# A change to a kernel

A Trainium2 kernel in raw Bass. Each change is traced through the code before it is run; then its result is given, and at the end why.

## The inputs

From the reference program:

~~~python
kernel_name = 'mk_vit_tower_cls_d2_tok_img768_r4_66144b'
~~~

The reference program's inputs, by name, type and shape:

~~~text
x: float32 [32, 3, 64, 64]
cls_tok: float32 [1, 1, 192]
L0_tok_W: float32 [192, 768]
L0_tok_b: float32 [192]
L0_attn_w_qkv: float32 [192, 576]
L0_attn_b_qkv: float32 [576]
L0_attn_w_l: float32 [12, 12]
L0_attn_b_l: float32 [12]
L0_attn_w_w: float32 [12, 12]
L0_attn_b_w: float32 [12]
L0_attn_w_proj: float32 [192, 192]
L0_attn_b_proj: float32 [192]
L0_ffn_norm_scale: float32 [192]
L0_ffn_gate_w: float32 [16, 192]
L0_ffn_gate_b: float32 [16]
L0_ffn_mlp1_w: float32 [16, 768, 192]
L0_ffn_mlp1_b: float32 [16, 768]
L0_ffn_mlp2_w: float32 [16, 192, 384]
L0_ffn_mlp2_b: float32 [16, 192]
L1_attn_Wb: float32 [192, 192]
L1_attn_bb: float32 [192]
L1_attn_Wd: float32 [192, 1]
L1_attn_bd: float32 [1]
L1_attn_Wi: float32 [192, 192]
L1_attn_bi: float32 [192]
L1_attn_gamma: float32 [192]
L1_attn_beta: float32 [192]
L1_ffn_router_w: float32 [192, 8]
L1_ffn_wi: float32 [8, 192, 768]
L1_ffn_wo: float32 [8, 768, 192]
~~~

## The kernel

This version passes the check below. Parts that the changes do not touch are left out, as marked.

~~~python
# ... lines 1 to 3 stand in the diff
F32 = mybir.dt.float32
F32R = mybir.dt.float32r
ALU = mybir.AluOpType
ACT = mybir.ActivationFunctionType
AX_X = mybir.AxisListType.X
IMAGES, PATCHES, DIM = 32, 16, 192
SEQ = PATCHES + 1
TOKENS = IMAGES * SEQ
IMG_TILE = 7
TILE = IMG_TILE * SEQ
NTILES = -(-IMAGES // IMG_TILE)
TILE_IMGS = [min(IMG_TILE, IMAGES - IMG_TILE * i) for i in range(NTILES)]
ROWS = [n * SEQ for n in TILE_IMGS]
HALF = TOKENS // 2
KA, KB = 128, DIM - 128
PIX = 768
PIXC = PIX // 128
HEADS, HDIM = 12, 16
HG = HEADS // 2
HROWS = HG * SEQ
HD = HG * HDIM
E0, F0, TOPK = 16, 384, 4
E1, F1 = 8, 768
C0, C1 = F0 // 128, F1 // 128
W1C = 768
W2C0, W2C1 = C0 * DIM, C1 * DIM
NBLK = DIM // 3
LIMIT = 7.0
# ... lines 32 to 36 left out
def layout(blocks):
    at, out = 0, {}
# ... lines 39 to 51 left out
def build(nc, xp, tokw, rows, pk1, pk2, w0, w1, out):
    ctx = ExitStack()
    with ctx:
        def sb(name, shape, dt=F32, stack=ctx):
            return stack.enter_context(nc.sbuf_tensor(name, shape, dt))
        def sem(name):
            return ctx.enter_context(nc.semaphore(name))
        pk2_sb = sb("pk2_sb", [128, PK2_COLS])
        rows_sb = sb("rows_sb", [16, RW_COLS])
        ident = sb("ident", [128, 128])
# ... lines 62 to 76 left out
        gexp = sb("gexp", [128, NTILES, E0])
        top8 = sb("top8", [128, NTILES, 8])
        above = sb("above", [128, NTILES, E0])
        equal = sb("equal", [128, NTILES, E0])
        same = [sb(f"same{k}", [128, NTILES, E0]) for k in range(2)]
        count = sb("count", [128, NTILES])
        comb = sb("comb", [128, NTILES, E0])
# ... lines 84 to 90 stand in the diff
        xb_hi = sb("xb_hi", [128, TOKENS], F32R)
        xb_hl = sb("xb_hl", [128, TOKENS], F32R)
        raw1 = [sb(f"raw1_{k}", [128, 2 * W1C]) for k in range(2)]
        raw2 = [sb(f"raw2_{k}", [128, W2C1]) for k in range(2)]
        w1_hi = [sb(f"w1_hi{k}", [128, 2 * W1C], F32R) for k in range(2)]
        w1_lo = [sb(f"w1_lo{k}", [128, 2 * W1C], F32R) for k in range(2)]
# ... lines 97 to 133 left out
        prod = sb("prod", [128, 3, 4, IMAGES // 2], stack=scan)
        hz = sb("hz", [128, 3, TOKENS], stack=scan)
        scan.close()
        hid_hi = [sb(f"hid_hi{k}", [128, C1, TOKENS], F32R) for k in range(2)]
        hid_lo = [sb(f"hid_lo{k}", [128, C1, TOKENS], F32R) for k in range(2)]
# ... lines 139 to 147 stand in the diff
            return pk1_sb[0:r, a:a + n]
        def p2(name, r=128):
            a, n = PK2[name]
            return pk2_sb[0:r, a:a + n]
        def rw(name, r=1):
            a, n = RW[name]
            return rows_sb[0:r, a:a + n]
        def tile_cols(i):
            return slice(TILE * i, TILE * i + ROWS[i])
# ... lines 157 to 166 left out
        smax_ready, lg_shift, exp_ready, ssum_ready, srec_ready, prob_ready = (
            sem(n) for n in ("smax_ready", "lg_shift", "exp_ready", "ssum_ready", "srec_ready", "prob_ready"))
        wmix_ready, mix_mm, abd_ready, proj_mm, h1_ready = (
            sem(n) for n in ("wmix_ready", "mix_mm", "abd_ready", "proj_mm", "h1_ready"))
        ssq_ready, rms_sd, rms_rs, t_ready = (sem(n) for n in ("ssq_ready", "rms_sd", "rms_rs", "t_ready"))
        xhi = [sem(f"xhi{k}") for k in range(2)]
        xlo = [sem(f"xlo{k}") for k in range(2)]
        xhl = [sem(f"xhl{k}") for k in range(2)]
# ... lines 175 to 185 stand in the diff
        scan_step = [sem(f"scan_step{k}") for k in range(2)]
        base2_ready, hz_act, hz_dve, ht_mm, ht_ready, h3_ready = (
# ... lines 188 to 208 stand in the diff
        @block.sync
        def _(sp):
            sp.dma_start(tokw_sb[:], tokw.rearrange("p (c d) -> p c d", d=DIM)).then_inc(tokw_in, 16)
            for i in range(NTILES):
                cols = slice(PIXC * TILE * i, PIXC * (TILE * i + ROWS[i]))
                sp.dma_start(xp_sb[:, cols], xp[:, cols]).then_inc(xp_in[i], 16)
            sp.dma_start(pk1_sb[:], pk1).then_inc(pk1_in, 16)
            sp.dma_start(rows_sb[:], rows).then_inc(rows_in, 16)
# ... lines 217 to 222 left out
            def load2(layer, dram, e, k):
                n = layer["W2"]
                sp.dma_start(raw2[k][:, 0:n], dram[bass.ds(e, 1), :, 2 * W1C:2 * W1C + n].rearrange("a p c -> (a p) c"))\
                  .then_inc(layer["s"]["raw2"][k], 16)
            for n, layer in enumerate(LAYERS):
                s = layer["s"]
                for k in range(2):
                    if n:
                        sp.wait_ge(LAYERS[0]["s"]["w1_hi"], 2 * (E0 - 1 + k))
                        sp.wait_ge(LAYERS[0]["s"]["w1_lo"], 2 * (E0 - 1 + k))
# ... lines 233 to 239 stand in the diff
                        sp.wait_ge(s["w1_hi"], 4 * i + 2 * k + 2)
# ... lines 241 to 247 stand in the diff
                sp.dma_start(out[tile_cols(i), :], h[0:ROWS[i], i, :]).then_inc(stored, 16)
            sp.wait_ge(stored, 16 * NTILES)
        @block.scalar
        def _(act):
            act.dma_start(ident[:], pk1[:, 0:128]).then_inc(ident_in, 16)
# ... lines 253 to 270 left out
            def split_w1(layer, e, k, pair, reused):
                s = layer["s"]
                act.wait_ge(s["raw1"][k], 16 * pair + 16)
                if reused:
                    act.wait_ge(s["up"], 6 * e - 6)
                for a in (0, W1C):
                    act.activation(w1_hi[k][:, a:a + W1C], raw1[k][:, a:a + W1C], ACT.Copy).then_inc(s["w1_hi"], 1)
            def split_w2(layer, e, k, pair, reused):
                s = layer["s"]
                act.wait_ge(s["raw2"][k], 16 * pair + 16)
                if reused:
                    act.wait_ge(s["down"], NTILES * e - NTILES)
                act.activation(w2_hi[k][:, 0:layer["W2"]], raw2[k][:, 0:layer["W2"]], ACT.Copy).then_inc(s["w2_hi"], 1)
# ... lines 284 to 298 left out
            def mixed_out(n):
                act.wait_ge(lg_mm, n + 1)
                at = QUARTERS[n]
                act.activation(lg[0:HROWS, at, :], ps[0:HROWS, 4 + at, 0:HALF], ACT.Identity,
                               bias=p1("bl")[0:HROWS, at // 2:at // 2 + 1]).then_inc(lg_ready, 1)
# ... lines 304 to 319 left out
            split_w1(LAYERS[0], 1, 1, 0, False)
            evac_transposed(1, 0)
            act.wait_ge(ssq_ready, 4)
            act.wait_ge(cleared, CLEARED)
            act.activation(roots[:], squares[:], ACT.Sqrt, bias=eps_col).then_inc(rms_sd, 1)
            evac_transposed(2, 0, 128)
            split_x(0, 2)
# ... lines 327 to 372 stand in the diff
                bank, a = 2 * (n // 2) + half, 64 * (n % 2)
                act.wait_ge(wall_mm, bank + 1)
                return act.activation(dst, ps[a:a + 64, bank, 0:HALF], func, bias=p2("ball")[a:a + 64, n:n + 1])
            for c in range(3):
                wall_out(ACT.Identity, bvec[0:64, c, :], c, 0).then_inc(bvec_ready, 1)
# ... lines 378 to 385 left out
            for half in range(2):
                for c in range(2):
                    bank, a, o = 4 + half, 64 * c, 64 * half
                    act.wait_ge(wall_mm, bank + 1)
                    act.activation(rmat[o:o + 64, :, c, 3, :].rearrange("p t b -> p b t"),
                                   ps[a:a + 64, bank, 0:HALF].rearrange(halves, t=SEQ), ACT.Identity,
                                   bias=p2("ball")[a:a + 64, 4 + c:5 + c]).then_inc(inj_ready, 1)
# ... lines 393 to 411 left out
            def period1(p, k, pair, age, has_up, has_next):
                layer, s = LAYERS[1], moe[1]
                for j in range(C1 if has_up else 0):
                    act.wait_ge(s["up"], 6 * p + j + 1)
                    if j == 0 and age > 1:
                        act.wait_ge(s["down"], NTILES * p - NTILES)
                    slot = 2 * (j % 3)
                    act.activation(hid_hi[k][:, j, :].rearrange("p (a b) -> p a b", a=2), ps[:, slot:slot + 2, 0:HALF],
                                   ACT.Relu).then_inc(s["hid_hi"], 1)
                    if age == 0 and j == 2:
                        exps(1, E1)
                if has_next:
                    split_w1(layer, p + 2, k, pair + 1, True)
                if has_up:
                    split_w2(layer, p, k, pair, age > 1)
            periods(act, E1, period1)
        @block.gpsimd
        def _(pool):
# ... lines 430 to 450 left out
            def make_period(layer):
                def period(p, k, pair, age, has_up, has_next):
                    if has_next:
                        low_w1(layer, p + 2, k, pair + 1, True)
                    if has_up:
                        low_w2(layer, p, k, pair, age > 1)
                return period
            pool.wait_ge(pk1_in, 16)
            pool.wait_ge(ln[0]["xn"], NTILES)
            for i, r in enumerate(ROWS):
                pool.tensor_tensor(h[0:r, i, :], h[0:r, i, :], p1("bp", r), ALU.add).then_inc(hb_ready, 1)
            low_w1(LAYERS[0], 0, 0, 0, False)
            low_w1(LAYERS[0], 1, 1, 0, False)
# ... lines 464 to 470 stand in the diff
            for i, r in enumerate(ROWS):
                pool.tensor_tensor(h[0:r, i, :], h[0:r, i, :], xn[0:r, i, :], ALU.add).then_inc(hx_ready, 1)
                pool.wait_ge(hx_ready, NTILES + 2 + i)
                pool.tensor_tensor(h[0:r, i, :], h[0:r, i, :], p2("beta", r), ALU.add).then_inc(base2_ready, 1)
            pool.wait_ge(rot_step, DQ_STEP)
            pool.wait_ge(sin_ready, 2)
            pool.tensor_tensor(wq[:], dq[:], cos_h[:].unsqueeze(1).to_broadcast([128, 3, HALF]), ALU.mult)\
# ... lines 478 to 482 left out
        def _(dve):
# ... lines 484 to 491 left out
            def layer_norm(k, src, ready):
                s = ln[k]
                row_stats(k, src, ready)
                dve.wait_ge(s["sd"], 1)
                dve.reciprocal(rstd[:], sd[:]).then_inc(s["step"], 1)
                dve.wait_ge(s["step"], NTILES + 1)
                for i, r in enumerate(ROWS):
                    dve.tensor_scalar(xn[0:r, i, :], src[0:r, i, :], mv[0:r, i, 0:1], rstd[0:r, i:i + 1], ALU.subtract,
                                      ALU.mult).then_inc(s["xn"], 1)
# ... lines 501 to 510 left out
            def router(k, E, top, on_probs):
# ... lines 512 to 517 left out
                over = [128, NTILES, E]
                key = x if on_probs else g
                bound = top8[:, :, top - 1:top].to_broadcast(over)
                def each(v):
                    return v.unsqueeze(2).to_broadcast(over)
                def normalize(v):
                    step(dve.tensor_reduce(gsum[:], v, AX_X, ALU.add))
# ... lines 525 to 531 stand in the diff
                            dve.tensor_tensor(gl[0:m, tiles, 0:E], bank[0:m, tiles, :], p2("gb", m).unsqueeze(1)
                                              .to_broadcast([m, tiles.stop - tiles.start, E]), ALU.add).then_inc(s["step"], 1)
                        else:
                            dve.tensor_copy(gl[0:m, tiles, 0:E], bank[0:m, tiles, :]).then_inc(s["step"], 1)
                    dve.wait_ge(s["step"], n[0])
                    step(dve.tensor_reduce(gmax[:], g, AX_X, ALU.max))
                    dve.tensor_tensor(x, g, each(gmax[:]), ALU.subtract).then_inc(s["shift"], 1)
# ... lines 539 to 552 left out
                def places(d0, d1):
                    d = d0
                    while d < d1:
                        turn = (d.bit_length() - 1) % 2
                        a, b = same[turn], same[1 - turn]
                        dve.tensor_copy(b[:, :, 0:d], a[:, :, 0:d]).then_inc(s["step"], 1)
                        n[0] += 1
                        step(dve.tensor_tensor(b[:, :, d:E], a[:, :, d:E], a[:, :, 0:E - d], ALU.add))
                        d *= 2
                def weights():
# ... lines 563 to 568 left out
                    last = dve.tensor_tensor(c, place, x, ALU.mult)
# ... lines 570 to 659 left out
            for i, r in enumerate(ROWS):
                dve.wait_ge(ln[1]["xn"], i + 1)
                dve.scalar_tensor_tensor(xw[0:r, i, :], xn[0:r, i, :], rroots[0:r, 1, i:i + 1], p2("scale", r), ALU.mult,
                                         ALU.mult)\
                   .then_inc(t_ready, 1)
            b1v = b1x[:].rearrange("p (e j) -> p e j", j=6)
            p2b = p2("b1").rearrange("p (e j) -> p e j", j=6)
            dve.tensor_copy(b1v[:, :, 0:C0], p2b[:, :, 0:C0]).then_inc(b1_ready, 1)
# ... lines 668 to 752 stand in the diff
                n[0] += 1
                ins.then_inc(rot_step, 1)
            def step(ins):
                part(ins)
                dve.wait_ge(rot_step, n[0])
            part(dve.memset(hs[:, :, 3, :], 1.0))
            for c in range(3):
                bank, a = 2 * (c // 2) + 1, 64 * (c % 2)
# ... lines 761 to 833 left out
            for i, r in enumerate(ROWS):
                dve.wait_ge(t_ready, NTILES + i + 1)
                dve.scalar_tensor_tensor(h[0:r, i, :], xw[0:r, i, :], rstd[0:r, i:i + 1], h[0:r, i, :], ALU.mult, ALU.add)\
                   .then_inc(h3_ready, 1)
# ... lines 838 to 843 stand in the diff
                for j in range(C1):
                    if has_up:
                        dve.wait_ge(s["hid_hi"], C1 * p + j + 1)
                        if j == 0 and age > 1:
                            dve.wait_ge(s["down"], NTILES * p - NTILES)
                        slot = 2 * (j % 3)
                        dve.scalar_tensor_tensor(hid_lo[k][:, j, :].rearrange("p (a b) -> p a b", a=2),
                                                 ps[:, slot:slot + 2, 0:HALF], 0.0,
                                                 hid_hi[k][:, j, :].bitcast(F32).rearrange("p (a b) -> p a b", a=2),
                                                 ALU.max, ALU.subtract).then_inc(s["hid_lo"], 1)
                        if age == 0 and j == 1:
                            logits()
                        elif age == 0 and j == 3:
                            probs()
                        elif age == 0 and j == 5:
                            largest()
                        elif age == 1 and j == 2:
                            places(1, E1)
                        elif age == 1 and j == 5:
                            weights()
                            dve.wait_ge(rt[1]["comb"], 1)
                if age:
                    for i in range(NTILES):
                        add_expert(s, p, k, i, age)
            periods(dve, E1, period1)
        @block.tensor
        def _(pe):
            def transposes(k, src, ready, b0, twice):
                for i, r in enumerate(ROWS):
# ... lines 873 to 876 left out
                    ins = pe.transpose(ps[0:KB, b, c:c + r], src[0:r, i, 128:DIM], ident[0:r, 0:r])
                    if twice:
                        ins = pe.matmul(ps[KB:128, b, c:c + r], src[0:r, i, 128:DIM], ident[0:r, 0:r], start=True,
# ... lines 880 to 884 left out
            def group(dst, pairs):
                for n, (a, b) in enumerate(pairs):
                    ins = pe.matmul(dst, a, b, start=(n == 0), stop=(n == len(pairs) - 1), skip_group_check=True)
                return ins
# ... lines 889 to 953 left out
            def attend(i):
                r = ROWS[i]
                pe.wait_ge(abd_ready, i + 1)
                for q in range(HEADS // 2):
                    at = 32 * (q % 4)
                    b, c = (q // 4, 128 * i) if i < 4 else (2, 128 * (q // 4))
                    ins = group(ps[at:at + 32, b, c:c + r],
# ... lines 961 to 968 left out
            for i, r in enumerate(ROWS):
                group(ps[0:r, 3 + i, 0:DIM], [
                    (xt[0:KA, 0, tile_cols(i)], p1("wp_a")),
                    (xt[0:KB, 1, tile_cols(i)], p1("wp_b", KB))]).then_inc(proj_mm, 1)
            transposes(2, xw, lambda i: pe.wait_ge(t_ready, i + 1), 0, True)
            xt_ready(2)
# ... lines 975 to 1005 stand in the diff
                                            stop=(n == len(parts) - 1), skip_group_check=True)
                    ins.then_inc(s["up"], 1)
            def down(layer, p, k, age, has_up):
                s, C, b = layer["s"], layer["C"], 1 - k
                pe.wait_ge(s["hid_lo"], C * p)
                pe.wait_ge(s["w2_hi"], p)
# ... lines 1012 to 1021 stand in the diff
                    for c in range(C):
                        w = slice(c * DIM, (c + 1) * DIM)
                        pairs += [(hid_hi[b][:, c, tile_cols(i)], w2_hi[b][:, w]), (hid_hi[b][:, c, tile_cols(i)], w2_lo[b][:, w]),
                                  (hid_lo[b][:, c, tile_cols(i)], w2_hi[b][:, w])]
                    group(ps[0:r, DOWN_BANKS[i], 0:DIM], pairs).then_inc(s["down"], 1)
# ... lines 1027 to 1058 stand in the diff
                for hh in range(2):
                    w = slice(2 * n * NBLK, min(2 * n + 2, 7) * NBLK)
                    at = ps[0:128, 2 * n + hh, 0:HALF] if n < 3 else ps[hh * 64:(hh + 1) * 64, 6, 0:HALF]
                    group(at, [(p2(name, kk)[:, w], xt[0:kk, kc, hh * HALF:(hh + 1) * HALF])
                               for kc, (name, kk) in enumerate((("wall_a", KA), ("wall_b", KB)))]).then_inc(wall_mm, 1)
            pe.wait_ge(hz_act, 3)
            pe.wait_ge(hz_dve, 3)
            pe.wait_ge(hx_ready, NTILES + 1)
            pe.wait_ge(inj_ready, 5)
            for i, r in enumerate(ROWS):
                a, b = tile_cols(i).start, tile_cols(i).stop
                for c in range(3):
                    at = ps[0:r, i, c * NBLK:(c + 1) * NBLK]
                    if b <= HALF:
                        ins = pe.transpose(at, hz[0:64, c, a:b], ident[0:64, 0:64])
                    elif a >= HALF:
                        ins = pe.transpose(at, hz[64:128, c, a:b], ident[64:128, 64:128])
                    else:
                        ins = pe.matmul(at, hz[:, c, a:b], p2("sel"), start=True, stop=True, skip_group_check=True)
                ins.then_inc(ht_mm, 1)
            transposes(4, xn, lambda i: pe.wait_ge(ln[4]["xn"], i + 1), 5, True)
            xt_ready(4)
            for i, r in enumerate(ROWS):
                group(ps[0:r, 6, i * E1:(i + 1) * E1], [
# ... lines 1083 to 1089 stand in the diff
        second = np.zeros((128, w.shape[1]), w.dtype)
        second[0:KB] = w[KA:DIM]
        return w[0:KA], second
    def every_row(v):
        return np.broadcast_to(v[None], (128, DIM))
    def pack(where, cols, parts, n=128):
        out = np.zeros((n, cols), np.float32)
        for name, (at, width) in where.items():
# ... lines 1098 to 1101 left out
    cols = np.zeros((PIX, IMAGES, SEQ), x.dtype)
    cols[:, :, 1:] = x
    cols = cols.reshape(PIXC, 128, TOKENS).transpose(1, 0, 2)
# ... lines 1105 to 1117 left out
    at = np.arange(HROWS)
# ... lines 1119 to 1141 left out
    def expert_blocks(first, second):
        E, C = first.shape[0], second.shape[1] // 128
        tail = first[:, KA:DIM]
# ... lines 1145 to 1164 left out
~~~

## The check

Each version is built for the chip and then run in the instruction-level simulator with its race detector on. The run must end, and the outputs must be finite and agree with the reference within bounds. A version can fail by a data race, a semaphore race, a deadlock, NaN or inf, wrong values, a read of memory that it has not written, or a refusal by the build. The simulator fills memory that was never written with NaN and refuses most reads of bytes that still belong to an earlier tile. The race detector takes semaphore waits and drains, with what follows from them, as order. Queue order serves between TensorE's matmuls and transposes, except in the row-tile case below; on another engine it does not order a compute instruction's write after an earlier compute instruction's read, whatever the distance. It also counts as data races, when nothing orders them, two engines on one PSUM bank and 32-partition quadrant, reads included; two matmuls from different row tiles of one tiling mode into one bank and quadrant; and two Pool instructions in which different Q7 cores both read or both write the same 16 partitions, the cores being counted from each operand's start partition. A wait on an engine's compute instruction covers its earlier compute instructions. Most reads of SBUF or PSUM bytes last written under another tensor's name are refused, padding included.

## Change 1, to the kernel above

~~~diff
--- before.py
+++ after.py
@@ -1,3 +1,4 @@
+import math
 from contextlib import ExitStack
 import concourse.bass as bass
 from concourse import mybir
@@ -84,7 +85,7 @@
         eps_t = sb("eps_t", [128, 1])
         hpi_t = sb("hpi_t", [128, 1])
         eps_col, half_pi_col = eps_t[:, 0:1], hpi_t[:, 0:1]
-        comb_t = sb("comb_t", [16, NTILES, 128])
+        comb_t = sb("comb_t", [16, TOKENS])
         b1x = sb("b1x", [128, E0 * 6])
         xa_hi = sb("xa_hi", [128, TOKENS], F32R)
         xa_lo = sb("xa_lo", [128, TOKENS], F32R)
@@ -139,9 +140,10 @@
         w2_hi = [sb(f"w2_hi{k}", [128, W2C1], F32R) for k in range(2)]
         w2_lo = [sb(f"w2_lo{k}", [128, W2C1], F32R) for k in range(2)]
         lin = sb("lin", [128, C0, TOKENS])
-        glu = sb("glu", [128, C0, TOKENS])
         gact = sb("gact", [128, C0, TOKENS])
-        aval = sb("aval", [128, C0, TOKENS])
+        comb_bc = sb("comb_bc", [128, E0, TOKENS])
+        acc = sb("acc", [128, 2, TOKENS])
+        comb_dram = nc.dram_tensor("comb_dram", (E0, TOKENS), F32).ap()
         ps = ctx.enter_context(nc.psum_tensor("ps", [128, 8, 512], F32))
         def p1(name, r=128):
             a, n = PK1[name]
@@ -175,11 +177,14 @@
         rt = [dict(mm=sem(f"rt{k}_mm"), step=sem(f"rt{k}_step"), shift=sem(f"rt{k}_shift"), exp=sem(f"rt{k}_exp"),
                    comb=sem(f"rt{k}_comb")) for k in range(2)]
         b1_ready, hx_ready, hb_ready, bw_in = (sem(n) for n in ("b1_ready", "hx_ready", "hb_ready", "bw_in"))
-        ct_mm, ct_ready, b2_mm, base_ready = (sem(n) for n in ("ct_mm", "ct_ready", "b2_mm", "base_ready"))
+        ct_mm, ct_ready, acc_ready, ot_mm, h2_ready = (sem(n) for n in ("ct_mm", "ct_ready", "acc_ready", "ot_mm", "h2_ready"))
+        comb_out = sem("comb_out")
+        comb_in = [sem(f"comb_in{k}") for k in range(3)]
         moe = [dict(raw1=[sem(f"m{k}_raw1_{j}") for j in range(2)], raw2=[sem(f"m{k}_raw2_{j}") for j in range(2)],
-                    **{n: sem(f"m{k}_{n}") for n in ("w1_hi", "w1_lo", "w2_hi", "w2_lo", "up", "glu", "lin", "clamp",
-                                                     "gact", "aval", "hid_hi", "hid_lo", "down", "y")})
-               for k in range(2)]
+                    **{n: sem(f"m{k}_{n}") for n in names})
+               for k, names in enumerate((
+                   ("w1_hi", "w1_lo", "w2_hi", "w2_lo", "up", "gact", "lin", "scaled", "clamp", "aval", "hid_hi", "hid_lo", "down"),
+                   ("w1_hi", "w1_lo", "w2_hi", "w2_lo", "up", "hid_hi", "hid_lo", "down", "y")))]
         wall_mm, bvec_ready, dec_ready, inj_ready = (sem(n) for n in ("wall_mm", "bvec_ready", "dec_ready", "inj_ready"))
         nsq_ready, norm_ready, ang_ready, sin_ready, rot_step, wq_ready = (
             sem(n) for n in ("nsq_ready", "norm_ready", "ang_ready", "sin_ready", "rot_step", "wq_ready"))
@@ -188,21 +193,24 @@
             sem(n) for n in ("base2_ready", "hz_act", "hz_dve", "ht_mm", "ht_ready", "h3_ready"))
         stored = sem("stored")
         DOWN_BANKS = (0, 1, 2, 6, 7)
-        BIAS_BANKS = (5, 3, 4, 5, 3)
+        ACC_BANKS = (0, 1, 2, 3)
+        OUT_BANKS = (4, 5, 6, 7, 0)
         QUARTERS = (0, 2, 1, 3)
         CLEARED = 7
+        COMB_SLOT = 4
+        GATE_MAX = LIMIT / (1.0 + math.exp(-1.702 * LIMIT))
         DQ_STEP = 15
         LAYERS = [
             dict(E=E0, C=C0, W2=W2C0, dram=w0, s=moe[0]),
             dict(E=E1, C=C1, W2=W2C1, dram=w1, s=moe[1]),
         ]
-        def periods(eng, n_experts, period):
+        def periods(eng, n_experts, period, ahead=2):
             period(0, 0, 0, 0, True, True)
             period(1, 1, 0, 1, True, True)
             with eng.Fori(0, n_experts // 2 - 2) as i:
                 period(2 * i + 2, 0, i + 1, 2, True, True)
                 period(2 * i + 3, 1, i + 1, 2, True, True)
-            period(n_experts - 2, 0, n_experts // 2 - 1, 2, True, False)
+            period(n_experts - 2, 0, n_experts // 2 - 1, 2, True, ahead == 1)
             period(n_experts - 1, 1, n_experts // 2 - 1, 2, True, False)
             period(n_experts, 0, n_experts // 2, 2, False, False)
         block = ctx.enter_context(nc.Block())
@@ -233,7 +241,7 @@
                     load1(layer, layer["dram"], k, k)
                     if n:
                         sp.wait_ge(LAYERS[0]["s"]["w2_hi"], E0 - 1 + k)
-                        sp.wait_ge(LAYERS[0]["s"]["w2_lo"], E0 - 1 + k)
+                        sp.wait_ge(LAYERS[0]["s"]["w2_lo"], 2 * (E0 - 1 + k))
                     load2(layer, layer["dram"], k, k)
                 with sp.Fori(0, layer["E"] // 2 - 1) as i:
                     for k in range(2):
@@ -241,7 +249,7 @@
                         sp.wait_ge(s["w1_lo"], 4 * i + 2 * k + 2)
                         load1(layer, layer["dram"], 2 * i + 2 + k, k)
                         sp.wait_ge(s["w2_hi"], 2 * i + k + 1)
-                        sp.wait_ge(s["w2_lo"], 2 * i + k + 1)
+                        sp.wait_ge(s["w2_lo"], (2 * i + k + 1) if n else (4 * i + 2 * k + 2))
                         load2(layer, layer["dram"], 2 * i + 2 + k, k)
             for i in range(NTILES):
                 sp.wait_ge(moe[1]["y"], NTILES * (E1 - 1) + i + 1)
@@ -327,46 +335,73 @@
             def exps(k, E):
                 act.wait_ge(rt[k]["shift"], 1)
                 act.activation(gexp[:, :, 0:E], gexp[:, :, 0:E], ACT.Exp).then_inc(rt[k]["exp"], 1)
+            def combine_out():
+                act.wait_ge(ct_mm, NTILES)
+                act.activation(comb_t[:, 0:4 * TILE].rearrange("p (t c) -> p t c", t=4),
+                               ps[0:E0, 0, :].rearrange("p (t c) -> p t c", t=4)[:, :, 0:TILE], ACT.Copy).then_inc(ct_ready, 1)
+                act.activation(comb_t[:, 4 * TILE:TOKENS], ps[0:E0, 1, 0:ROWS[4]], ACT.Copy).then_inc(ct_ready, 1)
+                act.wait_ge(ct_ready, 2)
+                act.dma_start(comb_dram[:, :], comb_t[:]).then_inc(comb_out, 16)
+                act.wait_ge(comb_out, 16)
+                for e in range(E0):
+                    act.dma_start(comb_bc[:, e, :], comb_dram[e:e + 1, :].partition_broadcast(128)).then_inc(comb_in[min(e, 2)], 16)
             def period0(p, k, pair, age, has_up, has_next):
                 layer, s = LAYERS[0], moe[0]
-                def linear(j):
-                    act.wait_ge(s["up"], 6 * p + 2 * j + 2)
+                def gated(c):
+                    act.wait_ge(s["up"], 6 * p + 2 * c + 1)
                     if age:
-                        act.wait_ge(s["aval"], C0 * p - C0 + j + 1)
-                    slot = 2 * ((2 * j + 1) % 3)
-                    act.activation(lin[:, j, :].rearrange("p (a b) -> p a b", a=2), ps[:, slot:slot + 2, 0:HALF],
-                                   ACT.Identity, bias=b1x[:, bass.ds(6 * p + 3 + j, 1)]).then_inc(s["lin"], 1)
-                def gated(j):
-                    act.wait_ge(s["glu"], C0 * p + j + 1)
-                    if age:
-                        act.wait_ge(s["aval"], C0 * p - C0 + j + 1)
-                    act.activation(gact[:, j, :], glu[:, j, :], ACT.Gelu_apprx_sigmoid).then_inc(s["gact"], 1)
-                def high(j, e, b):
-                    act.wait_ge(s["aval"], C0 * e + j + 1)
-                    if age > 1 and j == 0:
-                        act.wait_ge(s["down"], NTILES * p - NTILES)
-                    act.activation(hid_hi[b][:, j, :], aval[:, j, :], ACT.Copy).then_inc(s["hid_hi"], 1)
+                        act.wait_ge(s["aval"], C0 * p - C0 + c + 1)
+                    act.activation(gact[:, c, :].rearrange("p (a b) -> p a b", a=2), ps[:, 4:6, 0:HALF],
+                                   ACT.Gelu_apprx_sigmoid, bias=b1x[:, bass.ds(6 * p + c, 1)]).then_inc(s["gact"], 1)
+                def linear(c, e, old):
+                    act.wait_ge(s["up"], 6 * e + 2 * c + 2)
+                    if old:
+                        act.wait_ge(s["hid_lo"], C0 * e - C0 + c + 1)
+                    act.activation(lin[:, c, :].rearrange("p (a b) -> p a b", a=2), ps[:, 6:8, 0:HALF],
+                                   ACT.Identity, bias=b1x[:, bass.ds(6 * e + 3 + c, 1)]).then_inc(s["lin"], 1)
+                def high(c, e, old):
+                    act.wait_ge(s["aval"], C0 * e + c + 1)
+                    if old:
+                        act.wait_ge(s["down"], 6 * e - 6 + 2 * c + 2)
+                    act.activation(hid_hi[0][:, c, :], lin[:, c, :], ACT.Copy).then_inc(s["hid_hi"], 1)
+                def split_w1_half(a):
+                    act.wait_ge(s["raw1"][1 - k], 16 * (pair + k) + 16)
+                    act.wait_ge(s["up"], 6 * p)
+                    act.activation(w1_hi[1 - k][:, a:a + W1C], raw1[1 - k][:, a:a + W1C], ACT.Copy).then_inc(s["w1_hi"], 1)
+                def split_w2_whole():
+                    act.wait_ge(s["raw2"][k], 16 * pair + 16)
+                    if age > 1:
+                        act.wait_ge(s["down"], 6 * p - 6)
+                    act.activation(w2_hi[k][:].rearrange("p (c d) -> p c d", c=C0)[:, :, 0:DIM],
+                                   raw2[k][:, 0:W2C0].rearrange("p (c d) -> p c d", d=DIM), ACT.Copy).then_inc(s["w2_hi"], 1)
+                if age:
+                    linear(2, p - 1, age > 1)
+                    high(1, p - 1, age > 1)
                 if has_up:
-                    linear(0)
                     gated(0)
-                    linear(1)
-                    high(0, p, k)
+                    if age and has_next:
+                        split_w1_half(0)
+                    linear(0, p, age > 0)
+                if age:
+                    high(2, p - 1, age > 1)
+                if has_up:
                     gated(1)
-                    linear(2)
-                    gated(2)
-                    high(1, p, k)
-                if has_next:
-                    split_w1(layer, p + 2, k, pair + 1, True)
-                if not has_up:
-                    act.wait_ge(ct_mm, NTILES)
-                    act.activation(comb_t[:, 0:4, 0:TILE], ps[0:E0, 3, :].rearrange("p (t c) -> p t c", t=4)[:, :, 0:TILE],
-                                   ACT.Copy).then_inc(ct_ready, 1)
-                    act.activation(comb_t[:, 4, 0:ROWS[4]], ps[0:E0, 4, 0:ROWS[4]], ACT.Copy).then_inc(ct_ready, 1)
-                if has_up:
-                    split_w2(layer, p, k, pair, age > 1)
-                    high(2, p, k)
+                    if age and has_next:
+                        split_w1_half(W1C)
+                    linear(1, p, age > 0)
+                    if age == 0:
+                        gated(2)
+                        split_w2_whole()
+                        combine_out()
+                        high(0, p, age > 0)
+                    else:
+                        high(0, p, age > 0)
+                        gated(2)
+                        split_w2_whole()
             exps(0, E0)
-            periods(act, E0, period0)
+            periods(act, E0, period0, 1)
+            act.wait_ge(moe[0]["down"], 6 * E0)
+            act.activation(acc[:, 0, :].rearrange("p (a b) -> p a b", a=2), ps[:, 0:2, 0:HALF], ACT.Copy).then_inc(acc_ready, 1)
             root(2)
             evac_transposed(3, 5)
             def wall_out(func, dst, n, half):
@@ -464,7 +499,6 @@
             pool.wait_ge(ln[1]["xn"], NTILES)
             for i, r in enumerate(ROWS):
                 pool.tensor_tensor(h[0:r, i, :], h[0:r, i, :], xn[0:r, i, :], ALU.add).then_inc(hx_ready, 1)
-            periods(pool, E0, make_period(LAYERS[0]))
             pool.wait_ge(tr[3]["mm"], NTILES)
             pool.memset(hz[:], 0.0).then_inc(hx_ready, 1)
             pool.wait_ge(ln[2]["xn"], NTILES)
@@ -525,7 +559,7 @@
                     step(dve.reciprocal(grec[:], gsum[:]))
                 def logits():
                     dve.wait_ge(s["mm"], NTILES)
-                    bank = ps[:, 6, 0:NTILES * E].rearrange("p (t e) -> p t e", e=E)
+                    bank = ps[:, (3, 6)[k], 0:NTILES * E].rearrange("p (t e) -> p t e", e=E)
                     for tiles, m in ((slice(0, 4), TILE), (slice(4, 5), ROWS[4])):
                         n[0] += 1
                         if k == 0:
@@ -668,85 +702,86 @@
             dve.tensor_scalar(b1v[:, :, C0:6], p2b[:, :, C0:6], 1.0, None, ALU.add).then_inc(b1_ready, 1)
             evac_transposed(2, 0, 128)
             split_x(0)
-            def add_expert(s, p, k, i, age):
-                r = ROWS[i]
-                dve.wait_ge(s["down"], NTILES * p - NTILES + i + 1)
-                if age > 1 or i:
-                    dve.wait_ge(s["y"], NTILES * p - NTILES + i)
-                dve.scalar_tensor_tensor(h[0:r, i, :], ps[0:r, DOWN_BANKS[i], 0:DIM], comb[0:r, i, bass.ds(p - 1, 1)],
-                                         h[0:r, i, :], ALU.mult, ALU.add).then_inc(s["y"], 1)
-            def bias_rows():
-                dve.wait_ge(moe[0]["y"], NTILES * (E0 - 1))
-                for i, r in enumerate(ROWS):
-                    dve.wait_ge(b2_mm, i + 1)
-                    dve.tensor_tensor(h[0:r, i, :], ps[0:r, BIAS_BANKS[i], 0:DIM], h[0:r, i, :], ALU.add)\
-                       .then_inc(base_ready, 1)
-                dve.wait_ge(base_ready, NTILES)
             logits, probs, largest, places, weights = router(0, E0, TOPK, False)
             def period0(p, k, pair, age, has_up, has_next):
                 s = moe[0]
-                def gate(j):
-                    dve.wait_ge(s["up"], 6 * p + 2 * j + 1)
-                    if age:
-                        dve.wait_ge(s["gact"], C0 * p - C0 + j + 1)
-                    slot = 2 * ((2 * j) % 3)
-                    dve.tensor_scalar(glu[:, j, :].rearrange("p (a b) -> p a b", a=2), ps[:, slot:slot + 2, 0:HALF],
-                                      b1x[:, bass.ds(6 * p + j, 1)], LIMIT, ALU.add, ALU.min).then_inc(s["glu"], 1)
-                def clamp(j):
-                    dve.wait_ge(s["lin"], C0 * p + j + 1)
-                    dve.tensor_scalar(lin[:, j, :], lin[:, j, :], 1.0 + LIMIT, 1.0 - LIMIT, ALU.min, ALU.max)\
+                def scaled(c, e):
+                    dve.wait_ge(s["gact"], C0 * e + c + 1)
+                    dve.scalar_tensor_tensor(gact[:, c, :], gact[:, c, :], GATE_MAX, comb_bc[:, bass.ds(e, 1), :]
+                                             .rearrange("p a t -> p (a t)"), ALU.min, ALU.mult).then_inc(s["scaled"], 1)
+                def clamp(c, e):
+                    dve.wait_ge(s["lin"], C0 * e + c + 1)
+                    dve.tensor_scalar(lin[:, c, :], lin[:, c, :], 1.0 + LIMIT, 1.0 - LIMIT, ALU.min, ALU.max)\
                        .then_inc(s["clamp"], 1)
-                def value(j):
-                    dve.wait_ge(s["clamp"], C0 * p + j + 1)
-                    dve.wait_ge(s["gact"], C0 * p + j + 1)
-                    if age:
-                        dve.wait_ge(s["hid_lo"], C0 * p - C0 + j + 1)
-                    dve.tensor_tensor(aval[:, j, :], gact[:, j, :], lin[:, j, :], ALU.mult).then_inc(s["aval"], 1)
-                def low(j, e, b):
-                    dve.wait_ge(s["hid_hi"], C0 * e + j + 1)
-                    if age > 1 and j == 0:
-                        dve.wait_ge(s["down"], NTILES * p - NTILES)
-                    dve.tensor_tensor(hid_lo[b][:, j, :], aval[:, j, :], hid_hi[b][:, j, :].bitcast(F32), ALU.subtract)\
+                def value(c, e):
+                    dve.wait_ge(s["scaled"], C0 * e + c + 1)
+                    dve.wait_ge(s["clamp"], C0 * e + c + 1)
+                    dve.tensor_tensor(lin[:, c, :], gact[:, c, :], lin[:, c, :], ALU.mult).then_inc(s["aval"], 1)
+                def low(c, e, old):
+                    dve.wait_ge(s["hid_hi"], C0 * e + c + 1)
+                    if old:
+                        dve.wait_ge(s["down"], 6 * e - 6 + 2 * c + 2)
+                    dve.tensor_tensor(hid_lo[0][:, c, :], lin[:, c, :], hid_hi[0][:, c, :].bitcast(F32), ALU.subtract)\
                        .then_inc(s["hid_lo"], 1)
-                def add(i):
-                    if age == 1:
-                        dve.wait_ge(hx_ready, i + 1)
-                    if age:
-                        add_expert(s, p, k, i, age)
+                def low_w1_half(n):
+                    a = n * W1C
+                    dve.wait_ge(s["up"], 6 * p)
+                    dve.wait_ge(s["w1_hi"], 2 * p + 2 + n + 1)
+                    dve.tensor_tensor(w1_lo[1 - k][:, a:a + W1C], raw1[1 - k][:, a:a + W1C],
+                                      w1_hi[1 - k][:, a:a + W1C].bitcast(F32), ALU.subtract).then_inc(s["w1_lo"], 1)
+                def low_w2_whole():
+                    parts = w2_hi[1 - k][:].rearrange("p (c d) -> p c d", c=C0)
+                    raw = raw2[1 - k][:, 0:W2C0].rearrange("p (c d) -> p c d", d=DIM)
+                    if age > 2:
+                        dve.wait_ge(s["down"], 6 * p - 12)
+                    dve.wait_ge(s["w2_hi"], p)
+                    dve.tensor_tensor(parts[:, :, DIM:256], raw[:, :, KA:DIM], parts[:, :, KA:DIM].bitcast(F32), ALU.subtract)\
+                       .then_inc(s["w2_lo"], 1)
+                    dve.tensor_tensor(parts[:, :, 256:384], raw[:, :, 0:KA], parts[:, :, 0:KA].bitcast(F32), ALU.subtract)\
+                       .then_inc(s["w2_lo"], 1)
                 if age:
-                    low(2, p - 1, 1 - k)
-                if has_up:
-                    gate(0)
-                    clamp(0)
-                    gate(1)
-                    value(0)
-                    clamp(1)
-                    if age == 1:
-                        places(1, E0)
-                    gate(2)
-                    low(0, p, k)
-                    value(1)
-                if not has_up:
-                    bias_rows()
-                if age == 1:
+                    low_w2_whole()
+                    scaled(2, p - 1)
+                    clamp(2, p - 1)
+                    value(2, p - 1)
+                    low(1, p - 1, age > 1)
+                if age == 0:
+                    places(1, E0)
                     weights()
                     dve.wait_ge(rt[0]["comb"], 1)
-                add(0)
+                    dve.wait_ge(comb_in[0], 16)
+                if age == 1 and has_up:
+                    dve.wait_ge(comb_in[1], 16)
+                if age > 1 and has_up:
+                    dve.wait_ge(comb_in[2], 16 * (E0 - 2))
                 if has_up:
-                    clamp(2)
-                add(1)
+                    scaled(0, p)
+                    if age and has_next:
+                        low_w1_half(0)
+                    clamp(0, p)
+                    value(0, p)
+                if age:
+                    low(2, p - 1, age > 1)
                 if has_up:
-                    low(1, p, k)
-                add(2)
-                if has_up:
-                    value(2)
-                add(3)
-                add(4)
+                    scaled(1, p)
+                    if age and has_next:
+                        low_w1_half(1)
+                    clamp(1, p)
+                    value(1, p)
+                    low(0, p, age > 0)
             logits()
             largest()
             dve.wait_ge(b1_ready, 2)
-            periods(dve, E0, period0)
-            layer_norm(2, h, lambda i: dve.wait_ge(moe[0]["y"], NTILES * (E0 - 1) + i + 1))
+            periods(dve, E0, period0, 1)
+            dve.wait_ge(moe[0]["down"], 6 * E0)
+            dve.tensor_copy(acc[:, 1, :].rearrange("p (a b) -> p a b", a=2), ps[:, 2:4, 0:HALF]).then_inc(acc_ready, 1)
+            def combined(i):
+                r = ROWS[i]
+                dve.wait_ge(ot_mm, i + 1)
+                dve.wait_ge(hx_ready, i + 1)
+                dve.tensor_tensor(h[0:r, i, :], ps[0:r, OUT_BANKS[i], 0:DIM], h[0:r, i, :], ALU.add).then_inc(h2_ready, 1)
+                dve.wait_ge(h2_ready, i + 1)
+            layer_norm(2, h, combined)
             evac_transposed(3, 5)
             n = [0]
             def part(ins):
@@ -838,6 +873,13 @@
             layer_norm(4, h, lambda i: dve.wait_ge(h3_ready, i + 1))
             evac_transposed(4, 5, 128)
             split_x(1)
+            def add_expert(s, p, k, i, age):
+                r = ROWS[i]
+                dve.wait_ge(s["down"], NTILES * p - NTILES + i + 1)
+                if age > 1 or i:
+                    dve.wait_ge(s["y"], NTILES * p - NTILES + i)
+                dve.scalar_tensor_tensor(h[0:r, i, :], ps[0:r, DOWN_BANKS[i], 0:DIM], comb[0:r, i, bass.ds(p - 1, 1)],
+                                         h[0:r, i, :], ALU.mult, ALU.add).then_inc(s["y"], 1)
             logits, probs, largest, places, weights = router(1, E1, 1, True)
             def period1(p, k, pair, age, has_up, has_next):
                 s = moe[1]
@@ -975,31 +1017,71 @@
             pe.wait_ge(pk2_in, 16)
             pe.wait_ge(h1_ready, NTILES)
             for i, r in enumerate(ROWS):
-                group(ps[0:r, 6, i * E0:(i + 1) * E0], [
+                group(ps[0:r, 3, i * E0:(i + 1) * E0], [
                     (xt[0:KA, 0, tile_cols(i)], p2("gate_a")),
                     (xt[0:KB, 1, tile_cols(i)], p2("gate_b", KB))]).then_inc(rt[0]["mm"], 1)
+            def products(hi, lo, col):
+                a, b = slice(col, col + 128), slice(W1C + col, W1C + col + 128)
+                return [(hi[:, a], xa_hi), (hi[:, b], xb_hl), (hi[:, a], xa_lo), (lo[:, a], xa_hi), (lo[:, b], xb_hl)]
+            def up0(p, k, j, age):
+                s = moe[0]
+                if age or j > 1:
+                    pe.wait_ge(s["lin" if j % 2 else "gact"], C0 * p + j // 2)
+                col = (j // 2 + C0 * (j % 2)) * 128
+                parts = products(w1_hi[k], w1_lo[k], col)
+                for n, (w, x) in enumerate(parts):
+                    for hh in range(2):
+                        ins = pe.matmul(ps[:, 4 + 2 * (j % 2) + hh, 0:HALF], w, x[:, hh * HALF:(hh + 1) * HALF], start=(n == 0),
+                                        stop=(n == len(parts) - 1), skip_group_check=True)
+                ins.then_inc(s["up"], 1)
+            def down0(e, k, j, first, last):
+                s, c, hh = moe[0], j // 2, j % 2
+                cols = slice(hh * HALF, (hh + 1) * HALF)
+                w = w2_hi[k][:, c * 2 * DIM:(c + 1) * 2 * DIM]
+                main, tail, low = w[:, 0:128], w[:, 128:256], w[:, 256:384]
+                begin, end = first and c == 0, last and c == C0 - 1
+                hi, lo = hid_hi[0][:, c, cols], hid_lo[0][:, c, cols]
+                pe.wait_ge(s["w2_hi"], e + 1)
+                pe.wait_ge(s["hid_hi"], C0 * e + c + 1)
+                pe.matmul(ps[:, ACC_BANKS[hh], 0:HALF], main, hi, start=begin, stop=False, skip_group_check=True)
+                pe.wait_ge(s["w2_lo"], 2 * e + 2)
+                pe.matmul(ps[:, ACC_BANKS[hh], 0:HALF], low, hi, start=False, stop=False, skip_group_check=True)
+                pe.matmul(ps[:, ACC_BANKS[2 + hh], 0:HALF], tail, hi, start=begin, stop=False, skip_group_check=True)
+                pe.wait_ge(s["hid_lo"], C0 * e + c + 1)
+                pe.matmul(ps[:, ACC_BANKS[hh], 0:HALF], main, lo, start=False, stop=end, skip_group_check=True)
+                pe.matmul(ps[:, ACC_BANKS[2 + hh], 0:HALF], tail, lo, start=False, stop=end, skip_group_check=True)\
+                  .then_inc(s["down"], 1)
+            def combine_rows():
+                pe.wait_ge(rt[0]["comb"], 1)
+                for i, r in enumerate(ROWS):
+                    b, c = (0, 128 * i) if i < 4 else (1, 0)
+                    pe.transpose(ps[0:E0, b, c:c + r], comb[0:r, i, :], ident[0:r, 0:r]).then_inc(ct_mm, 1)
+            def period0(p, k, pair, age, has_up, has_next):
+                s = moe[0]
+                if has_up:
+                    pe.wait_ge(s["w1_hi"], 2 * p + 2)
+                    pe.wait_ge(s["w1_lo"], 2 * p + 2)
+                if age == 1:
+                    pe.wait_ge(ct_ready, 2)
+                for j in range(6):
+                    if has_up:
+                        up0(p, k, j, age)
+                    if age:
+                        down0(p - 1, 1 - k, j, age == 1, not has_up)
+                    if age == 0 and j == COMB_SLOT:
+                        combine_rows()
             def up(layer, p, k, age):
                 s = layer["s"]
                 pe.wait_ge(s["w1_hi"], 2 * p + 2)
                 pe.wait_ge(s["w1_lo"], 2 * p + 2)
-                hi, lo, first = w1_hi[k], w1_lo[k], age == 0
+                first = age == 0
                 for j in range(6):
                     if age > 1 and j < 2:
                         pe.wait_ge(s["y"], NTILES * p - 2 * NTILES + 2 + j)
-                    if layer is LAYERS[0]:
-                        col = (j // 2 + C0 * (j % 2)) * 128
-                        if j in (1, 3, 5) and not (first and j < 3):
-                            pe.wait_ge(s["glu"], C0 * p + (0, 1, 2)[j // 2])
-                        elif j in (0, 2, 4) and not (first and j < 3):
-                            pe.wait_ge(s["lin"], C0 * p + (-1, 0, 1)[j // 2])
-                    else:
-                        col = j * 128
-                        if not (first and j < 3):
-                            pe.wait_ge(s["hid_lo"], C1 * p + j - 2)
+                    if not (first and j < 3):
+                        pe.wait_ge(s["hid_lo"], C1 * p + j - 2)
                     slot = 2 * (j % 3)
-                    a, b = slice(col, col + 128), slice(W1C + col, W1C + col + 128)
-                    parts = [(hi[:, a], xa_hi[:]), (hi[:, b], xb_hl[:]), (hi[:, a], xa_lo[:]), (lo[:, a], xa_hi[:]),
-                             (lo[0:KB, b], xb_hl[0:KB, :])]
+                    parts = products(w1_hi[k], w1_lo[k], j * 128)
                     for n, (w, x) in enumerate(parts):
                         for hh in range(2):
                             ins = pe.matmul(ps[:, slot + hh, 0:HALF], w, x[:, hh * HALF:(hh + 1) * HALF], start=(n == 0),
@@ -1012,10 +1094,7 @@
                 pe.wait_ge(s["w2_lo"], p)
                 for i, r in enumerate(ROWS):
                     if i in (0, 2) and has_up:
-                        if layer is LAYERS[0]:
-                            pe.wait_ge(s["glu" if i else "lin"], C0 * p + (C0 if i else 2))
-                        else:
-                            pe.wait_ge(s["hid_lo"], C1 * p + (5 if i else 4))
+                        pe.wait_ge(s["hid_lo"], C1 * p + (5 if i else 4))
                     elif age > 1 and (i > 2 or not has_up):
                         pe.wait_ge(s["y"], NTILES * p - 2 * NTILES + i + 1)
                     pairs = []
@@ -1027,32 +1106,22 @@
             def x_split(k):
                 pe.wait_ge(xhi[k], 3)
                 pe.wait_ge(xlo[k], 2)
-            def make_period(layer, routing, last_work):
-                def period(p, k, pair, age, has_up, has_next):
-                    if has_up:
-                        up(layer, p, k, age)
-                    else:
-                        last_work()
-                    if age == 1:
-                        pe.wait_ge(routing["shift"], 1)
-                    if age:
-                        down(layer, p, k, age, has_up)
-                return period
-            def bias_rows():
-                pe.wait_ge(rt[0]["comb"], 1)
-                pe.wait_ge(moe[0]["glu"], C0 * E0)
-                pe.wait_ge(moe[0]["lin"], C0 * E0)
-                for i, r in enumerate(ROWS):
-                    b, c = (3, 128 * i) if i < 4 else (4, 0)
-                    pe.transpose(ps[0:E0, b, c:c + r], comb[0:r, i, :], ident[0:r, 0:r]).then_inc(ct_mm, 1)
-                pe.wait_ge(ct_ready, 2)
-                for i, r in enumerate(ROWS):
-                    if i >= 3:
-                        pe.wait_ge(base_ready, i - 2)
-                    pe.matmul(ps[0:r, BIAS_BANKS[i], 0:DIM], comb_t[:, i, 0:r], rw("b2", E0), start=True, stop=True)\
-                      .then_inc(b2_mm, 1)
+            def period1(p, k, pair, age, has_up, has_next):
+                if has_up:
+                    up(LAYERS[1], p, k, age)
+                if age == 1:
+                    pe.wait_ge(rt[1]["shift"], 1)
+                if age:
+                    down(LAYERS[1], p, k, age, has_up)
             x_split(0)
-            periods(pe, E0, make_period(LAYERS[0], rt[0], bias_rows))
+            periods(pe, E0, period0, 1)
+            pe.wait_ge(acc_ready, 2)
+            for i, r in enumerate(ROWS):
+                at = ps[0:r, OUT_BANKS[i], :]
+                pe.matmul(at[:, 0:DIM], comb_t[:, tile_cols(i)], rw("b2", E0), start=True, stop=False, skip_group_check=True)
+                pe.matmul(at[:, 0:KA], acc[:, 0, tile_cols(i)], ident[:], start=False, stop=False, skip_group_check=True)
+                pe.matmul(at[:, KA:DIM], acc[:, 1, tile_cols(i)], p2("sel"), start=False, stop=True, skip_group_check=True)\
+                  .then_inc(ot_mm, 1)
             transposes(3, xn, lambda i: pe.wait_ge(ln[2]["xn"], i + 1), 5, False)
             xt_ready(3)
             for n in range(4):
@@ -1083,7 +1152,7 @@
                     (xt[0:KA, 0, tile_cols(i)], p2("rout_a")),
                     (xt[0:KB, 1, tile_cols(i)], p2("rout_b", KB))]).then_inc(rt[1]["mm"], 1)
             x_split(1)
-            periods(pe, E1, make_period(LAYERS[1], rt[1], lambda: None))
+            periods(pe, E1, period1)
 def lay_out(a):
     import numpy as np
     def ab(w):
~~~

### Trace

**1. Hunks in order.**
- `math` import.
- `comb_t` becomes `[16, TOKENS]`.
- `glu` and `aval` go; `comb_bc` (34816 B per partition), `acc` (4352 B) and the DRAM tensor `comb_dram` come.
- New semaphores: `acc_ready`, `ot_mm`, `h2_ready`, `comb_out`, `comb_in[3]`, `scaled`. `moe[0]` loses `y` and `glu`.
- ACC banks are 0-3 and OUT banks 4-7 and 0. `periods` gains `ahead`.
- SP: layer-0 `w2_lo` targets double.
- ACT: `combine_out` and a new `period0`. Pool: the layer-0 periods go.
- DVE: router 0 logits move to bank 3, `period0` is new, `combined` is new, and `add_expert` moves.
- PE: gates go to bank 3, with new `up0`, `down0`, `combine_rows` and output matmuls. `up` and `down` are reduced to layer 1.

**2. Bank 3 for the logits.** Projection wrote banks `3 + i`, and PE waits `h1_ready, NTILES` before the gate groups, as it did for bank 6. Accumulation into bank 3 starts in period 1, after PE waited `rt[0]["comb"]`. That increment lies behind DVE's logits read, so the read is ordered.

**3. Up banks.** `up0` writes bank pair 4,5 for even j and 6,7 for odd j. At p=0, j=2 waits gact≥1 and j=3 waits lin≥1. At p=1, j=0 waits gact≥3 and j=1 waits lin≥3. ACT reads exactly 4:6 and 6:8. The bias pointer `b1x` is read by ACT now for both halves. `exps(0, E0)` waits DVE's `shift`, which follows both `b1x` writes on DVE, so they are covered.

**4. Single hidden buffers.**
- `linear(c,e)` overwrites `lin`, which also holds the value. It waits hid_lo≥3e-3+c+1, so `low` of e-1 has read it, and `low` waited on `high`'s `hid_hi`.
- `gated` waits `aval` of the previous expert before overwriting `gact`.
- `high` and `low` wait down≥6e-6+2c+2. Each expert adds 6, and the value 6(e-1)+2c+2 is chunk c's second half. At e=1, c=0 this is 2.
- `scaled`, `clamp` and `value` on DVE are joined by waits on `scaled` and `clamp`.

**5. W1 halves.** Period 1 (k=1, pair 0) waits raw1[0]≥32, which is expert 2's load, and up≥6. Period 2 waits raw1[1]≥32. Period 14 (pair 7) waits raw1[1]≥128, the eighth load, and `ahead == 1` makes `has_next` true there. DVE waits w1_hi≥2p+3 and 2p+4, and at p=1 these are 5 and 6.

Can PE's w1_lo≥4 be met by a DVE increment, since Pool makes the first four? DVE's first one follows `scaled(0,1)`, which needs gact≥4, hence up≥7, hence PE past that wait. Pool's four therefore always come first.

**6. W2.** `w2_hi` is 1152 columns, or 3 × 384. ACT fills 0:192, and DVE fills 192:256 (low tail) and 256:384 (low main). `tail` spans 128:256, the high and low tails stacked, which `sel` adds.

The guard `if age > 2` never holds, because ages stop at 2. Does that leave the old readers of columns 192:384 unprotected? DVE waits w2_hi≥p, and ACT's write of expert p-1 waited down≥6(p-1)-6 = 6p-12 whenever p-1≥2. That is the same value, so the order follows through ACT. SP's 4i+2k+2 equals two increments for each expert up to e=2i+k. The layer-1 targets 30 and 32 match experts 14 and 15.

**7. Combine path at p=0.** PE transposes into banks 0 and 1 after j=4, having waited `comb`. DVE makes `comb` before any `scaled`, so there is no cycle. PE then issues j=5 (lin≥2, which ACT reaches before `combine_out`). ACT waits ct_mm≥5 and fills columns 0:476 and 476:544 of `comb_t`. It waits ct_ready≥2, stores, waits comb_out≥16, and issues 16 broadcasts. DVE waits comb_in[0]≥16, comb_in[1]≥16 and comb_in[2]≥224, which is 14 × 16. Full sums are waited, as the Trainium skill's DMA page asks. PE waits ct_ready≥2 before accumulating into banks 0 and 1. Whether the builder accepts the shape given by `partition_broadcast` on a `[1, 544]` view is not shown.

**8. Steady-state cycle search, period p.** PE alternates up0(p,j) and down0(p-1,j). down j=0 needs w2_lo≥2p, the first work of DVE's period. down j=2 needs `high(1,p-1)` and `low(1,p-1)`, both early in the period and dependent only on up≥6p. down j=4 needs `high(2,p-1)`, which sits after `linear(0,p)` (up j=1, already issued). `low(2,p-1)` follows `value(0,p)`, also available. up j=4 needs `gated(1,p)`, which needs up j=2. `high(0,p)` needs down j=1 of this period, issued earlier. The last period (p=16) has no ups, and its remaining linear, high and low steps close on up≥96. No loop of waits appears.

**9. Arithmetic.** x·sigmoid(1.702x) stays below its value at 7 for smaller x and rises above 7, so taking the minimum with `GATE_MAX` equals the old clamp before the activation. Scaling by the combine weight before the down product is linear. The start flag is set only for expert 0, c=0, once per accumulator bank. Output: `comb_t`·b2 starts the whole 192 columns, then the identity and `sel` matmuls add onto them.

**10. End of layer 0.** Both evacuations wait down≥96 and touch different banks (0:2 and 2:4). PE waits acc_ready≥2, which also covers ACT's last reads of banks 4-7 and bank 0. `combined` waits ot_mm and hx_ready. Pool's removed periods took waits with them, but its next writes sit behind `tr[3]["mm"]`, after all layer-0 PE work, so `hz` cannot land on live `w2_hi` bytes. PE transposes into banks 5-7 wait on the LayerNorm output, after DVE's reads.

**11. Full-height `lo[:, b]`.** `products` now reads rows 64:128 of `w1_lo`'s second half, where 0:KB was read before. DVE writes all 128 rows for experts 2 and up. For experts 0 and 1, Pool's `low_w1` writes them, and those lines are left out. If written, they add only the small low·low term.

**12. Space.** Net growth is about 26 KB in the region after `scan.close()`. The allocations of lines 97-133 are left out, so a total cannot be formed.

**13. Weighing.** No printed line gives a fault. The riskiest new access is the single `hid_hi[0]`/`lin` reuse, closed by `act.wait_ge(s["down"], 6 * e - 6 + 2 * c + 2)` and the `hid_lo` wait in `linear`. Unseen risks are space, the rows Pool writes and the broadcast shape. The forecast is a pass.

Verdict before the run: it passes the check (chance of passing: 73 in 100).

### Result

The version passed the check. It also gave the right result on a Trainium2 chip.

## Why change 1 passed

A near version failed with a data race:

~~~text
PsumBankConflict: PSUM bank conflict (core 0): DVE READ(ps) and the earlier PE WRITE(ps) both use PSUM bank 6, partitions 0-31, and nothing orders them: the earlier instruction is PE instruction #265 and engine DVE is only synchronized with PE instructions through #248.
Prior Instruction I-2540 :  PE Matmult out=[dt.float32@ps_set+3072:[[4096, 128], [1, 272]]] in=[dt.float32r@xa_hi_set:[[544, 128], [1, 272]], dt.float32r@w1_lo0_set+384:[[1536, 128], [1, 128]]] start_tensor_calc=False stop_tensor_calc=False tile_size=(128, 128) tile_position=(0, 0) 
[cut]
~~~

From that version to this one:

~~~diff
--- before.py
+++ after.py
@@ -250,5 +250,5 @@
                         load1(layer, layer["dram"], 2 * i + 2 + k, k)
                         sp.wait_ge(s["w2_hi"], 2 * i + k + 1)
-                        sp.wait_ge(s["w2_lo"], (2 - n) * (2 * i + k + 1))
+                        sp.wait_ge(s["w2_lo"], (2 * i + k + 1) if n else (4 * i + 2 * k + 2))
                         load2(layer, layer["dram"], 2 * i + 2 + k, k)
             for i in range(NTILES):
@@ -560,5 +560,5 @@
                 def logits():
                     dve.wait_ge(s["mm"], NTILES)
-                    bank = ps[:, 6, 0:NTILES * E].rearrange("p (t e) -> p t e", e=E)
+                    bank = ps[:, (3, 6)[k], 0:NTILES * E].rearrange("p (t e) -> p t e", e=E)
                     for tiles, m in ((slice(0, 4), TILE), (slice(4, 5), ROWS[4])):
                         n[0] += 1
@@ -1018,5 +1018,5 @@
             pe.wait_ge(h1_ready, NTILES)
             for i, r in enumerate(ROWS):
-                group(ps[0:r, 6, i * E0:(i + 1) * E0], [
+                group(ps[0:r, 3, i * E0:(i + 1) * E0], [
                     (xt[0:KA, 0, tile_cols(i)], p2("gate_a")),
                     (xt[0:KB, 1, tile_cols(i)], p2("gate_b", KB))]).then_inc(rt[0]["mm"], 1)
@@ -1042,4 +1042,5 @@
                 begin, end = first and c == 0, last and c == C0 - 1
                 hi, lo = hid_hi[0][:, c, cols], hid_lo[0][:, c, cols]
+                pe.wait_ge(s["w2_hi"], e + 1)
                 pe.wait_ge(s["hid_hi"], C0 * e + c + 1)
                 pe.matmul(ps[:, ACC_BANKS[hh], 0:HALF], main, hi, start=begin, stop=False, skip_group_check=True)
~~~

The easiest place to break was the bank holding layer 0's router logits. In the near version the gate groups wrote bank 6 and DVE's `logits()` read it. `up0` now puts odd j in banks 6 and 7. Its guard `if age or j > 1:` gives j=1 of expert 0 no wait on any consumer.

The message fits that write. Offset 3072 is 6 × 512, and `w1_lo0_set+384` is column 384, which is j=1. The write is PE #265, while DVE is synchronised only through #248. The DVE instruction is not printed; it is likely the `logits()` read. `dve.wait_ge(s["mm"], NTILES)` covers the gate matmuls, not the later up matmuls.

This version moves both sides to bank 3: `group(ps[0:r, 3, i * E0:(i + 1) * E0], [` and `ps[:, (3, 6)[k], 0:NTILES * E]`. The next PE write of bank 3 is `down0` for expert 0. By then PE has passed `pe.wait_ge(rt[0]["comb"], 1)`, raised on DVE after the logits read.

The rule is stated by the check and by the Trainium skill's PSUM page: two engines on one bank and quadrant, reads included, must be ordered. Queue order on PE says nothing about DVE.

The trace in hindsight. The forecast was right. Step 2 named the move to bank 3 and the `comb` wait behind which its next writes stand. Step 3 did not say that j=1 of expert 0 writes bank 6 with no consumer wait, which is why the move was needed.

Step 8 is false in "dependent only on up≥6p": `high(1, p-1)` also waits `aval`, and from p=2 `down` ≥ 6p-8, while `low(1, p-1)` stands behind `low_w2_whole`, which waits `w2_hi` ≥ p. Those come from earlier work or without a loop, so its conclusion stands.

Step 11's "DVE writes all 128 rows for experts 2 and up" holds for layer 0 only: layer 1's `up` also calls `products`, and DVE's `period1` writes no `w1_lo`, so those rows rest on Pool for every expert of layer 1.

Steps 5, 11 and 12 leaned on left-out lines: Pool's increments, the rows Pool writes, and space. The pass settles the space and the broadcast shape of step 7.

To carry over. When a rewrite gives a loop new PSUM banks, check its unguarded first-trip matmuls against every other engine's still-pending read of those banks, such as a router's logits read, and find the wait that orders each pair.
